# A decoder layer and a second attention layer, each with feed-forward

A Trainium2 kernel in raw Bass, and a series of changes to it. Each change is traced through the code, then its result is given.

For each of eight batches the kernel runs three attention jobs of sixteen heads, A, C and L, in slots of sixteen steps, with dense work placed at fixed steps by `STEPS`. TensorE computes scores, transposes probabilities in `turn` and multiplies by `values`, VectorE takes the row maxima, ScalarE the exponentials, Pool builds masks and finishes layer norms, and SyncE loads inputs and stores results. Scores, row maxima and exponentials are issued `LEAD_S`, `LEAD_M` and `LEAD_E` heads ahead, over rotating score banks, `neg_scores` slots and `probs` slots. The dense stages outside `NO_PSUM` alternate between two PSUM stage banks, whose bank and use number come from `USES`. Ordering between engines is by hand-counted semaphores, whose wait values in the batch loop are linear functions of the loop index.

## The inputs

The reference program's inputs, by name, type and shape:

~~~text
x: float32 [8, 256, 128]
ctx_1024: float32 [8, 256, 128]
fside_1x16xSxS2_0: float32 [1, 16, 256, 256]
mask_BxSxS2_bk1: bool [8, 256, 256]
mask_BxSxS2_bk0: bool [8, 256, 256]
L0_xattn_attn_2d_bias: float32 [1, 16, 256, 256]
L0_xattn_sa_wq: float32 [128, 128]
L0_xattn_sa_bq: float32 [128]
L0_xattn_sa_wk: float32 [128, 128]
L0_xattn_sa_bk: float32 [128]
L0_xattn_sa_wv: float32 [128, 128]
L0_xattn_sa_bv: float32 [128]
L0_xattn_sa_wo: float32 [128, 128]
L0_xattn_sa_bo: float32 [128]
L0_xattn_sa_g: float32 [128]
L0_xattn_sa_b: float32 [128]
L0_xattn_ca_wq: float32 [128, 128]
L0_xattn_ca_bq: float32 [128]
L0_xattn_ca_wk: float32 [128, 128]
L0_xattn_ca_bk: float32 [128]
L0_xattn_ca_wv: float32 [128, 128]
L0_xattn_ca_bv: float32 [128]
L0_xattn_ca_wo: float32 [128, 128]
L0_xattn_ca_bo: float32 [128]
L0_xattn_ca_g: float32 [128]
L0_xattn_ca_b: float32 [128]
L0_xattn_ff_w1: float32 [128, 512]
L0_xattn_ff_b1: float32 [512]
L0_xattn_ff_w2: float32 [512, 128]
L0_xattn_ff_b2: float32 [128]
L0_xattn_ff_g: float32 [128]
L0_xattn_ff_b: float32 [128]
L1_xattn_qn_w: float32 [128]
L1_xattn_qn_b: float32 [128]
L1_xattn_cn_w: float32 [128]
L1_xattn_cn_b: float32 [128]
L1_xattn_n2_w: float32 [128]
L1_xattn_n2_b: float32 [128]
L1_xattn_q_w: float32 [128, 128]
L1_xattn_kv_w: float32 [128, 256]
L1_xattn_proj_w: float32 [128, 128]
L1_xattn_proj_b: float32 [128]
L1_xattn_fc1_w: float32 [128, 512]
L1_xattn_fc1_b: float32 [512]
L1_xattn_fc2_w: float32 [512, 128]
L1_xattn_fc2_b: float32 [128]
~~~

## The kernel

This version passes the check below. Parts that the changes do not touch are left out, as marked.

~~~python
import concourse.bass as bass
from concourse import mybir
from contextlib import ExitStack
B, S, D, H, F = 8, 256, 128, 16, 512
P = 128
HD = D // H
NT = S // P
HG = 4
NG = H // HG
PARTS = 4
EPS = 1e-5
MASKED = -2.0 ** 100
SCALE = {"A": float(D) ** -0.5, "C": float(D) ** -0.5, "L": float(HD) ** -0.5}
WEIGHTS = ["Aq", "Ak", "Av", "Cq", "Ck", "Cv", "Ao", "Co", "Lq", "Lk", "Lv", "Lo"]
W_FF = {"w1": 12 * D, "w2": 12 * D + F, "fc1": 12 * D + 2 * F, "fc2": 12 * D + 3 * F}
W_COLS = 12 * D + 4 * F
COLUMN = {"Aq": 0, "Ak": 1, "Cq": 2, "Ck": 3, "b1": 4, "fc1_b": 8}
N_COLUMN = 12
VECTORS = ["Av_b", "Cv_b", "Ao_b", "Co_b", "Lo_b", "ln_A_g", "ln_A_b", "ln_C_g", "ln_C_b", "ln_F_g", "ln_F_b",
           "ln_Q_g", "ln_Q_b", "ln_K_g", "ln_K_b", "ln_N_g", "ln_N_b", "ff_b2", "fc2_b"]
LEAD_S, LEAD_M, LEAD_E = 3, 2, 1
S_BANKS, T_BANKS = 3, 2
COPY_ON_DVE = (1, 3)
STEPS = {
    "first": {2: [("qk", "C", 1, 0)], 3: [("split", "C", 1, 0)], 4: [("v", "C", 1, 0)], 6: [("sel", "C", 1, 0)],
              7: [("sel", "C", 1, 1)], 8: [("sel", "C", 1, 2)], 9: [("sel", "C", 1, 3)], 12: [("fin", "A", 1, 0)]},
    "C": {0: [("qk", "A", 1, 0)], 1: [("split", "A", 1, 0)], 2: [("v", "A", 1, 0)], 4: [("fin", "A", 0, 1)],
          5: [("sel", "A", 1, 0)], 6: [("oT", "A", 0, 0)], 7: [("sel", "A", 1, 1)], 8: [("oproj", "A", 0, 0)],
          9: [("sel", "A", 1, 2)], 10: [("sel", "A", 1, 3)], 12: [("fin", "C", 0, 0), ("maskA", "A", 1, 0)]},
    "L": {0: [("qk", "C", 1, 0)], 1: [("split", "C", 1, 0)], 2: [("v", "C", 1, 0)], 4: [("fin", "C", 0, 1)],
          5: [("sel", "C", 1, 0)], 6: [("oT", "C", 0, 0), ("resA", "A", 1, 0)], 7: [("sel", "C", 1, 1)],
          8: [("oproj", "C", 0, 0)], 9: [("sel", "C", 1, 2)], 10: [("sel", "C", 1, 3)], 11: [("ffT", "F", 0, 0)],
          12: [("fin", "L", -1, 0)], 13: [("ff1", "F", 0, 0)], 14: [("ff1", "F", 0, 1)]},
    "A": {0: [("ff2", "F", 0, 0)], 1: [("lnK", "K", 0, 0)], 3: [("lnQ", "Q", 0, 0)], 4: [("fin", "L", -1, 1)],
          6: [("oT", "L", -1, 0)], 7: [("lT", "L", 0, 0)], 8: [("oproj", "L", -1, 0)], 9: [("qk", "L", 0, 0)],
          10: [("split", "L", 0, 0), ("v", "L", 0, 0), ("resL", "L", 0, 0)], 12: [("fin", "A", 1, 0), ("maskL", "L", 0, 0)],
          11: [("sel", "L", 0, 0)], 13: [("sel", "L", 0, 1)], 14: [("sel", "L", 0, 2)], 15: [("sel", "L", 0, 3)]},
}
NO_PSUM = ("maskA", "maskL", "resA", "resL", "lnK", "lnQ", "split")
PREPARE = [("qk", 0), ("split", 0), ("v", 0), ("sel", 0), ("sel", 1), ("sel", 2), ("sel", 3)]
def stages(kind, i, h):
    known = isinstance(i, int)
    return [(s, j, i + d, p) for s, j, d, p in STEPS[kind].get(h, []) if not known or 0 <= i + d < B]
def number_stage_banks():
    found, before = {}, [0, 0]
    def segment(uses):
        for n, use in enumerate(uses):
            found[use] = (n % 2, before[n % 2])
            before[n % 2] += 1
    def of(kind, i):
        return [u for h in range(H) for u in stages(kind, i, h) if u[0] not in NO_PSUM]
    segment([(s, "A", 0, p) for s, p in PREPARE if s not in NO_PSUM] + of("first", -1) + of("C", 0) + of("L", 0) + of("A", 0))
    for i in range(1, B - 1):
        segment(of("C", i) + of("L", i) + of("A", i))
    segment(of("C", B - 1) + of("L", B - 1) + of("A", B - 1) + of("L", B) + of("A", B))
    return found
USES = number_stage_banks()
def two_layers(nc: bass.Bass, t_x, t_xT, t_c, t_cT, t_mask_a, t_mask_l, t_bias_a, t_bias_c, t_weights, t_columns,
               t_vectors, t_select, t_identity, t_out):
    f32, f32r, bf16, u8 = mybir.dt.float32, mybir.dt.float32r, mybir.dt.bfloat16, mybir.dt.uint8
    ALU, ACT = mybir.AluOpType, mybir.ActivationFunctionType
    with ExitStack() as ctx:
        def sb(name, shape, dt=f32):
            return ctx.enter_context(nc.sbuf_tensor(name, shape, dt))
        def bank(name):
            return ctx.enter_context(nc.psum_tensor(name, [P, 512], f32))
        def sem(name):
            return ctx.enter_context(nc.semaphore(name))
        bias = {"A": sb("bias_a", [P, H, NT, S]), "C": sb("bias_c", [P, H, NT, S])}
        q_stack = {j: sb(f"q_stack_{j}", [P, NG, S], f32r) for j in "ACL"}
        k_stack = {j: sb(f"k_stack_{j}", [P, NG, S], f32r) for j in "ACL"}
        values = {j: sb(f"values_{j}", [P, NT, H, 32]) for j in "ACL"}
        neg_scores = sb("neg_scores", [P, 4, NT, S])
        neg_max_a = sb("neg_max_a", [P, NT, H])
        neg_max_cl = sb("neg_max_cl", [P, NT, H])
        probs = sb("probs", [P, 2, NT, S])
        probsT = sb("probsT", [P, 2, HG, NT, S])
        headsT = sb("headsT", [P, NG, S])
        sums = sb("sums", [P, NT, H // 2])
        inverse = sb("inverse", [P, NT, H // 2])
        attended = {j: sb(f"attended_{j}", [P, NT, D]) for j in "ACL"}
        attendedT = sb("attendedT", [P, S])
        qk_plain = sb("qk_plain", [P, 2, S])
        qk_high = sb("qk_high", [P, 2, S], f32r)
        qk_low = sb("qk_low", [P, 2, S], f32r)
# ... lines 86 to 88 left out
        select = sb("select", [P, PARTS, NG, P], f32r)
        identity = sb("identity", [P, P])
        identity16 = sb("identity16", [P, P], bf16)
        xT, cT = sb("xT", [P, S]), sb("cT", [P, S])
        x_tok, c_tok = sb("x_tok", [P, NT, D]), sb("c_tok", [P, NT, D])
        mask_a8, mask_l8 = sb("mask_a8", [P, NT, S], u8), sb("mask_l8", [P, NT, S], u8)
        mask_a, mask_l = sb("mask_a", [P, NT, S], bf16), sb("mask_l", [P, NT, S], bf16)
        residual = {j: sb(f"residual_{j}", [P, NT, D]) for j in "ACL"}
        summed = sb("summed", [P, NT, D])
        ff_out = sb("ff_out", [P, NT, D])
# ... lines 99 to 107 left out
        def vec(name):
            return vectors[:, VECTORS.index(name), :]
        def vec2(name):
            return vectors[:, VECTORS.index(name):VECTORS.index(name) + 1, :].broadcast_to([P, NT, D])
        def weight(name):
            n = WEIGHTS.index(name)
            return weights[:, n * D:(n + 1) * D]
# ... lines 115 to 148 left out
        LN_STEPS = {k: 3 * NT + (2 if k == "F" else 1) for k in "ACFQKN"}
        LN_PARTS = {k: 4 if k in "AN" else 3 for k in "ACFQKN"}
        def wait(eng, semaphore, value):
            if not isinstance(value, int) or value > 0:
                eng.wait_ge(semaphore, value)
        def settle(eng, value):
            if not isinstance(value, int):
                eng.nop(nofuse=True)
        OFFSET = {(s, j, p): d for kind in "CLA" for u in STEPS[kind].values() for s, j, d, p in u}
        def normalised(eng, k, b, plus=0):
            wait(eng, ln_done[k], b * LN_PARTS[k] + (3 + plus))
        def use_of(stage, job, b, part):
            if isinstance(b, int):
                return USES[(stage, job, b, part)]
            b2 = 2 + OFFSET[(stage, job, part)]
            at, first = USES[(stage, job, b2, part)]
            _, second = USES[(stage, job, b2 + 1, part)]
            return at, b * (second - first) + (first - b2 * (second - first))
        def stage_taken(eng, stage, job, b, part):
            at, before = use_of(stage, job, b, part)
            wait(eng, stage_read[at], before + 1)
        def stage_full(eng, stage, job, b, part):
            at, before = use_of(stage, job, b, part)
            wait(eng, stage_filled[at], before + 1)
            return stage_bank[at], stage_read[at]
        def stage_free(eng, stage, job, b, part):
            at, before = use_of(stage, job, b, part)
            wait(eng, stage_read[at], before)
            return stage_bank[at], stage_filled[at]
        PER = 3 * H
        def times(t, per=1, plus=0):
            i, c = t
            return i * (PER * per) + (c * per + plus)
        def copies(t, on_dve):
            i, c = t
            mine = [h for h in range(HG) if (h in COPY_ON_DVE) == on_dve]
            return i * (PER // HG * len(mine)) + (c // HG * len(mine) + sum(h <= c % HG for h in mine))
        def group(t):
            i, c = t
            return i * (PER // HG) + c // HG
        def fins_before(t):
            i, c = t
            return i * (PER // (H // 2)) + c // (H // 2)
        def later(t, n):
            return t[0], t[1] + n
        def run_jobs(eng, warm, step):
            def slot(kind, i, job, b, t0, prev, nxt):
                for h in range(H):
                    step(h, kind, i, job, b, t0, prev, nxt)
            warm("A", 0, (0, 0))
            slot("first", -1, "A", 0, (0, 0), None, ("C", 0, (0, 16)))
            slot("C", 0, "C", 0, (0, 16), ("A", (0, 0)), None)
            slot("L", 0, None, 0, None, ("C", (0, 16)), None)
            warm("A", 1, (0, 32))
            slot("A", 0, "A", 1, (0, 32), None, ("C", 1, (1, 0)))
            with eng.Fori(1, B - 1) as i:
                slot("C", i, "C", i, (i, 0), ("A", (i, -16)), ("L", i - 1, (i, 16)))
                slot("L", i, "L", i - 1, (i, 16), ("C", (i, 0)), ("A", i + 1, (i, 32)))
                slot("A", i, "A", i + 1, (i, 32), ("L", (i, 16)), ("C", i + 1, (i, 48)))
            z = B - 1
            slot("C", z, "C", z, (z, 0), ("A", (z, -16)), ("L", z - 1, (z, 16)))
            slot("L", z, "L", z - 1, (z, 16), ("C", (z, 0)), None)
            slot("A", z, None, 0, None, ("L", (z, 16)), None)
            warm("L", z, (z, 32))
            slot("L", z + 1, "L", z, (z, 32), None, None)
            slot("A", z + 1, None, 0, None, ("L", (z, 32)), None)
        def ahead(h, lead, job, b, t0, nxt):
            if job is None:
                return None
            if h + lead < H:
                return job, b, h + lead, later(t0, h + lead)
            if nxt is None:
                return None
            return nxt[0], nxt[1], h + lead - H, later(nxt[2], h + lead - H)
        def last_head(use, t0, prev):
            if use[0] != "fin":
                return None
            return later(t0, H // 2 - 1) if use[3] == 0 else later(prev[1], H - 1)
        block = ctx.enter_context(nc.Block())
        @block.sync
        def _(sp):
            for_w = weights[:, 0:6 * D]
            sp.dma_start(xT[:], t_xT[0]).then_inc(load["xT"], 16)
            sp.dma_start(for_w, t_weights[:, 0:6 * D]).then_inc(constants, 16)
            sp.dma_start(columns[:], t_columns).then_inc(constants, 16)
            sp.dma_start(probsT[:, 0, :, :, :].rearrange("p a b c -> p (a b c)"), t_select).then_inc(constants, 16)
            sp.dma_start(identity[:], t_identity).then_inc(constants, 16)
            sp.dma_start(vectors[:], t_vectors.rearrange("(a n) d -> a n d", a=1)
                         .broadcast_to([P, len(VECTORS), D])).then_inc(constants, 16)
            sp.dma_start(mask_a8[:], t_mask_a[0].rearrange("(t p) k -> p t k", p=P)).then_inc(load["mask_a"], 16)
            sp.dma_start(cT[:], t_cT[0]).then_inc(load["cT"], 16)
            for j, source in (("A", t_bias_a), ("C", t_bias_c)):
                for g in range(NG):
                    for h in range(g * HG, g * HG + HG):
                        sp.dma_start(bias[j][:, h, :, :], source[h].rearrange("(t p) k -> p t k", p=P))\
                            .then_inc(bias_in[j][g], 16)
                if j == "A":
                    sp.dma_start(x_tok[:], t_x[0].rearrange("(t p) d -> p t d", p=P)).then_inc(load["x"], 16)
                    sp.dma_start(weights[:, 6 * D:], t_weights[:, 6 * D:]).then_inc(late_weights, 16)
            def load_batch(i, more):
                if more:
                    wait(sp, split_done["C"], i * 2 + 2)
                    settle(sp, i)
                    sp.dma_start(xT[:], t_xT[i + 1]).then_inc(load["xT"], 16)
                    wait(sp, mask_ready["A"], i + 1)
                    settle(sp, i)
                    sp.dma_start(mask_a8[:], t_mask_a[i + 1].rearrange("(t p) k -> p t k", p=P))\
                        .then_inc(load["mask_a"], 16)
                    wait(sp, res_ready["A"], i + 1)
                    settle(sp, i)
                    sp.dma_start(x_tok[:], t_x[i + 1].rearrange("(t p) d -> p t d", p=P)).then_inc(load["x"], 16)
                    wait(sp, heads_ready, group((i, 0) if not isinstance(i, int) or i > 0 else (0, H)) + 1)
                    settle(sp, i)
                    sp.dma_start(cT[:], t_cT[i + 1]).then_inc(load["cT"], 16)
                wait(sp, ln_steps["K"], i * LN_STEPS["K"])
                settle(sp, i)
                sp.dma_start(c_tok[:], t_c[i].rearrange("(t p) d -> p t d", p=P)).then_inc(load["c"], 16)
                wait(sp, mask_ready["L"], i * 1)
                settle(sp, i)
                sp.dma_start(mask_l8[:], t_mask_l[i].rearrange("(t p) k -> p t k", p=P)).then_inc(load["mask_l"], 16)
            load_batch(0, True)
            with sp.Fori(1, B - 1) as i:
                load_batch(i, True)
            load_batch(B - 1, False)
            with sp.Fori(0, B) as b:
                sp.wait_ge(results_ready, b + 1)
                settle(sp, b)
                sp.dma_start(t_out[b].rearrange("(t p) d -> p t d", p=P), x2[:, b, :, :]).then_inc(stored, 16)
            sp.wait_ge(stored, B * 16)
        @block.tensor
        def _(pe):
            def scores(job, b, h, t):
                g, j = h // HG, h % HG
                out = score_bank[t[1] % S_BANKS]
                if h == 0 and isinstance(b, int):
                    stage_taken(pe, "v", job, b, 0)
                    for n in range(4):
                        stage_taken(pe, "sel", job, b, n)
                if h == 0 and job == "A":
                    wait(pe, mask_ready["A"], b + 1)
                wait(pe, maxima_ready, times(t, NT, -NT * (S_BANKS - 1)))
                if job == "A":
                    pe.matmul(out[:], identity16[:], mask_a[:].rearrange("p t k -> p (t k)"), start=True, stop=False,
                              skip_group_check=True)
                for qt in range(NT):
                    last = pe.matmul(out[:, qt * S:(qt + 1) * S],
                                     q_stack[job][32 * j:32 * j + 32, g, qt * P:(qt + 1) * P],
                                     k_stack[job][32 * j:32 * j + 32, g, :], start=job != "A", stop=True,
                                     skip_group_check=True)
                last.then_inc(scores_ready, 1)
            def turn(h, t):
                out = turn_bank[h % T_BANKS]
                before = later(t, -T_BANKS)
                wait(pe, copied_dve if before[1] % HG in COPY_ON_DVE else copied_act,
                     copies(before, before[1] % HG in COPY_ON_DVE))
                wait(pe, exps_ready, times(t, NT, NT))
                for qt in range(NT):
                    for kt in range(NT):
                        last = pe.transpose(out[:, kt * S + qt * P:kt * S + (qt + 1) * P],
                                            probs[:, h % 2, qt, kt * P:(kt + 1) * P], identity[:])
                last.then_inc(turned, 1)
            def weigh_values(job, g, t):
                n = g % 2
                for on_dve in (False, True):
                    wait(pe, copied_dve if on_dve else copied_act, copies(t, on_dve))
                wait(pe, heads_copied, group(t))
                for kt in range(NT):
                    for j in range(HG):
                        last = pe.matmul(head_bank[32 * j:32 * j + 32, n * S:(n + 1) * S],
                                         values[job][:, kt, g * HG + j, :], probsT[:, n, j, kt, :],
                                         start=kt == 0, stop=kt == NT - 1, skip_group_check=True)
                last.then_inc(heads_ready, 1)
            def dense(use, t_fin):
                stage, job, b, part = use
                if stage in NO_PSUM:
                    return
                if stage == "fin":
                    wait(pe, heads_copied, group(t_fin) + 1)
                elif stage == "oT":
                    if isinstance(b, int) and b == 0:
                        pe.wait_ge(late_weights, 16)
                    stage_taken(pe, "fin", job, b, 1)
                elif stage == "oproj":
                    stage_taken(pe, "oT", job, b, 0)
                elif stage == "qk" and job == "L":
                    stage_taken(pe, "lT", job, b, 0)
                elif stage == "qk":
                    source = "xT" if job == "A" else "cT"
                    wait(pe, load[source], b * 16 + 16)
                elif stage == "sel":
                    wait(pe, split_done[job], b * 2 + 2)
                elif stage == "v" and job == "L":
                    stage_taken(pe, "lT", job, b, 0)
                elif stage == "lT":
                    normalised(pe, "K", b)
                    normalised(pe, "Q", b)
                elif stage == "ffT":
                    normalised(pe, "C", b)
                elif stage == "ff1":
                    stage_taken(pe, "ffT", job, b, 0)
                elif stage == "ff2":
                    stage_taken(pe, "ff1", job, b, 0)
                    stage_taken(pe, "ff1", job, b, 1)
                out, filled = stage_free(pe, *use)
                if stage == "fin":
                    for qt in range(NT):
                        for n in range(2):
                            at = (2 * qt + n) * P
                            last = pe.transpose(out[:, at:at + P], headsT[:, 2 * part + n, qt * P:(qt + 1) * P],
                                                identity[:])
                elif stage == "oT":
                    for qt in range(NT):
# ... lines 361 to 393 left out
                elif stage == "ff2":
                    last = from_hidden(out, "w2")
                last.then_inc(filled, 1)
            def hidden(out, w, part):
                for n in range(2):
                    at = W_FF[w] + (2 * part + n) * P
                    last = pe.matmul(out[:, n * S:(n + 1) * S], weights[:, at:at + P], ffT[:], start=True, stop=True)
                return last
            def from_hidden(out, w):
                for qt in range(NT):
                    for c in range(F // P):
                        at = W_FF[w] + c * D
                        last = pe.matmul(out[:, qt * D:(qt + 1) * D], hiddenT[:, c, qt * P:(qt + 1) * P],
                                         weights[:, at:at + D], start=c == 0, stop=c == F // P - 1)
                return last
            def warm(job, b, t0):
                for h in range(LEAD_S):
                    scores(job, b, h, later(t0, h))
            def step(h, kind, i, job, b, t0, prev, nxt):
                far = ahead(h, LEAD_S, job, b, t0, nxt)
                if far:
                    scores(*far)
                for use in stages(kind, i, h):
                    dense(use, last_head(use, t0, prev))
                if job:
                    turn(h, later(t0, h))
                if h == 1 and prev:
                    weigh_values(prev[0], NG - 1, later(prev[1], H - 1))
                elif h % HG == 1 and h > 1 and job:
                    g = h // HG - 1
                    weigh_values(job, g, later(t0, g * HG + HG - 1))
            pe.wait_ge(constants, 5 * 16)
            pe.wait_ge(const_steps, 4)
            pe.wait_ge(pads_ready, 6)
            for stage, part in PREPARE:
                dense((stage, "A", 0, part), None)
            run_jobs(pe, warm, step)
            def turn_rows(b):
                normalised(pe, "N", b)
                wait(pe, rows_copied, b)
                for qt in range(NT):
                    last = pe.transpose(score_bank[0][:, qt * P:(qt + 1) * P], normed["A"][:, qt, :], identity[:])
                last.then_inc(rows_turned, 1)
            def feed_forward(b, more):
                wait(pe, rows_copied, b + 1)
                for n in range(2):
                    wait(pe, gelus_ready, b * 2 + (n - 1))
                    hidden(stage_bank[n], "fc1", n).then_inc(hidden_ready, 1)
                if more:
                    turn_rows(b + 1)
                wait(pe, gelus_ready, b * 2 + 2)
                wait(pe, results_ready, b)
                from_hidden(score_bank[1], "fc2").then_inc(out_ready, 1)
# ... lines 447 to 452 left out
        def _(dve):
            def maximum(job, b, h, t):
                source = score_bank[t[1] % S_BANKS]
                least = neg_max_a if job == "A" else neg_max_cl
                if job in "AC" and isinstance(b, int) and b == 0 and h % HG == 0:
                    dve.wait_ge(bias_in[job][h // HG], HG * 16)
                if job == "L" and h == 0:
                    wait(dve, mask_ready["L"], b + 1)
                wait(dve, scores_ready, times(t, 1, 1))
                wait(dve, exps_ready, times(t, NT, -3 * NT))
                settle(dve, b)
                for qt in range(NT):
                    dve.tensor_tensor_reduce(
                        out=neg_scores[:, h % 4, qt, :], in0=source[:, qt * S:(qt + 1) * S],
                        in1=mask_l[:, qt, :] if job == "L" else bias[job][:, h, qt, :], scale=-1.0, scalar=3.0e38,
                        op0=ALU.add, op1=ALU.min, accum_out=least[:, qt, h:h + 1]).then_inc(maxima_ready, 1)
            def copy_turned(h, t):
                n = (h // HG) % 2
                wait(dve, turned, times(t, 1, 1))
                wait(dve, heads_ready, group(t) - 1)
                dve.tensor_copy(probsT[:, n, h % HG, :, :].rearrange("p a b -> p (a b)"), turn_bank[h % T_BANKS][:])\
                    .then_inc(copied_dve, 1)
            def layer_norm(k, b, source, first=0):
                done, n = ln_steps[k], b * LN_STEPS[k] + first
                for qt in range(NT):
                    dve.bn_stats(out=stats[k][:, qt, :], in_=source(qt)).then_inc(done, 1)
                for qt in range(NT):
                    dve.wait_ge(done, n + 1 + qt)
                    settle(dve, b)
                    dve.bn_aggr(out=mean_var[k][:, qt, :], in_=stats[k][:, qt, :]).then_inc(done, 1)
                dve.wait_ge(done, n + 2 * NT)
                dve.tensor_scalar(mean_var[k][:, :, 1], mean_var[k][:, :, 1], EPS, None, ALU.add).then_inc(done, 1)
                to = normed["A"] if k == "N" else normed[k]
                for qt in range(NT):
                    dve.scalar_tensor_tensor(out=to[:, qt, :], in0=source(qt), scalar=mean_var[k][:, qt, 0:1],
                                             in1=vec(f"ln_{k}_g"), op0=ALU.subtract, op1=ALU.mult).then_inc(done, 1)
            def dense(use, t_fin):
                stage, job, b, part = use
                if stage == "fin":
# ... lines 492 to 498 left out
                    else:
                        dve.tensor_copy(sums[:], rows[:, :, :, HD]).then_inc(fin_steps, 1)
                    dve.wait_ge(fin_steps, steps + 1)
                    dve.reciprocal(inverse[:], sums[:]).then_inc(fin_steps, 1)
# ... lines 503 to 551 left out
                elif stage == "lnK":
                    dve.wait_ge(load["c"], b * 16 + 16)
                    layer_norm("K", b, lambda qt: c_tok[:, qt, :])
            def warm(job, b, t0):
                for h in range(LEAD_M):
                    maximum(job, b, h, later(t0, h))
            def step(h, kind, i, job, b, t0, prev, nxt):
                far = ahead(h, LEAD_M, job, b, t0, nxt)
                if far:
                    maximum(*far)
                if job and h % HG in COPY_ON_DVE:
                    copy_turned(h, later(t0, h))
                for use in stages(kind, i, h):
                    dense(use, last_head(use, t0, prev))
            dve.wait_ge(constants, 5 * 16)
            dve.tensor_copy(select[:].rearrange("p a g c -> p (a g c)"),
                            probsT[:, 0, :, :, :].rearrange("p a b c -> p (a b c)")).then_inc(const_steps, 1)
            dve.tensor_copy(identity16[:], identity[:]).then_inc(const_steps, 1)
            for job in "AC":
                at = COLUMN[job + "q"]
                dve.tensor_scalar(columns[:, at:at + 1], columns[:, at:at + 1], SCALE[job], None, ALU.mult)\
                    .then_inc(const_steps, 1)
            for stage, part in PREPARE:
                dense((stage, "A", 0, part), None)
            run_jobs(dve, warm, step)
            def norm_rows(b):
                wait(dve, rows_copied, b)
                layer_norm("N", b, lambda qt: x2[:, b, qt, :])
            def add_result(b):
                normalised(dve, "N", b, 1)
                wait(dve, out_ready, b + 1)
                dve.tensor_tensor(x2[:, b, :, :], score_bank[1][:, 0:NT * D].rearrange("p (t d) -> p t d", t=NT),
                                  residual["A"][:], op=ALU.add).then_inc(results_ready, 1)
            stage_taken(dve, "oproj", "L", B - 1, 0)
            norm_rows(0)
            norm_rows(1)
            add_result(0)
            with dve.Fori(1, B - 1) as b:
                norm_rows(b + 1)
                add_result(b)
            add_result(B - 1)
        @block.scalar
        def _(act):
            def exponentials(h, t, job):
                least = neg_max_a if job == "A" else neg_max_cl
                wait(act, turned, times(t, 1, -1))
                for qt in range(NT):
                    wait(act, maxima_ready, times(t, NT, qt + 1))
                    act.activation(probs[:, h % 2, qt, :], neg_scores[:, h % 4, qt, :], ACT.Exp,
                                   bias=least[:, qt, h:h + 1], scale=-1.0).then_inc(exps_ready, 1)
            def copy_turned(h, t):
                n = (h // HG) % 2
                wait(act, turned, times(t, 1, 1))
                wait(act, heads_ready, group(t) - 1)
                act.activation(probsT[:, n, h % HG, :, :].rearrange("p a b -> p (a b)"), turn_bank[h % T_BANKS][:],
                               ACT.Copy).then_inc(copied_act, 1)
            def copy_heads(t, g):
                n = g % 2
                wait(act, heads_ready, group(t) + 1)
                act.activation(headsT[:, g, :], head_bank[:, n * S:(n + 1) * S], ACT.Copy).then_inc(heads_copied, 1)
            def dense(use):
                stage, job, b, part = use
                if stage == "qk":
                    source, read = stage_full(act, *use)
                    if job == "L":
                        act.activation(qk_plain[:, 0, :], source[:, 0:S], ACT.Copy, scale=SCALE[job])
                        act.activation(qk_plain[:, 1, :], source[:, S:2 * S], ACT.Copy).then_inc(read, 1)
                    else:
                        at = COLUMN[job + "q"]
                        act.activation(qk_plain[:, 0, :], source[:, 0:S], ACT.Identity, bias=columns[:, at:at + 1],
                                       scale=SCALE[job])
                        act.activation(qk_plain[:, 1, :], source[:, S:2 * S], ACT.Identity,
                                       bias=columns[:, at + 1:at + 2]).then_inc(read, 1)
                elif stage == "sel" and part % 2 == 0:
                    source, read = stage_full(act, *use)
                    to = (q_stack if part // 2 == 0 else k_stack)[job]
                    act.activation(to[:, 0:2, :].rearrange("p g s -> p (g s)"), source[:], ACT.Copy).then_inc(read, 1)
                elif stage == "v" and job == "L":
                    source, read = stage_full(act, *use)
                    act.activation(values[job][:, :, :, 0:HD],
                                   source[:, 0:NT * D].rearrange("p (t h c) -> p t h c", t=NT, h=H), ACT.Copy)\
                        .then_inc(read, 1)
                elif stage in ("oT", "ffT"):
                    source, read = stage_full(act, *use)
                    act.activation((attendedT if stage == "oT" else ffT)[:], source[:, 0:S], ACT.Copy).then_inc(read, 1)
                elif stage == "lT":
                    source, read = stage_full(act, *use)
                    act.activation(lT[:].rearrange("p a s -> p (a s)"), source[:], ACT.Copy).then_inc(read, 1)
                elif stage == "ff1":
                    source, read = stage_full(act, *use)
                    hidden(source, part, ACT.Relu, "b1").then_inc(read, 1)
            def hidden(source, part, func, bias_name):
                for n in range(2):
                    c = 2 * part + n
                    at = COLUMN[bias_name] + c
                    last = act.activation(hiddenT[:, c, :], source[:, n * S:(n + 1) * S], func,
                                          bias=columns[:, at:at + 1])
                return last
            def warm(job, b, t0):
                exponentials(0, t0, job)
            def step(h, kind, i, job, b, t0, prev, nxt):
                far = ahead(h, LEAD_E, job, b, t0, nxt)
                if far:
                    exponentials(far[2], far[3], far[0])
                if job and h % HG not in COPY_ON_DVE:
                    copy_turned(h, later(t0, h))
                if h == 2 and prev:
                    copy_heads(later(prev[1], H - 1), NG - 1)
                elif h % HG == 2 and h > 2 and job:
                    copy_heads(later(t0, (h // HG - 1) * HG), h // HG - 1)
                for use in stages(kind, i, h):
                    dense(use)
            act.wait_ge(constants, 5 * 16)
            act.wait_ge(const_steps, 4)
            for stage, part in PREPARE:
                dense((stage, "A", 0, part))
            run_jobs(act, warm, step)
            def copy_rows(b):
                wait(act, rows_turned, b + 1)
                act.activation(ffT[:], score_bank[0][:, 0:S], ACT.Copy).then_inc(rows_copied, 1)
            def gelus(b):
                for n in range(2):
                    wait(act, hidden_ready, b * 2 + (n + 1))
                    hidden(stage_bank[n], n, ACT.Gelu, "fc1_b").then_inc(gelus_ready, 1)
# ... lines 676 to 681 left out
        def _(pool):
            def normalise(k, b):
                to = normed["A"] if k == "N" else normed[k]
                n = b * LN_PARTS[k]
                wait(pool, ln_steps[k], b * LN_STEPS[k] + (LN_STEPS[k] - NT))
                pool.tensor_tensor(rstd[k][:], mean_var[k][:, :, 1], minus_half[:], op=ALU.pow).then_inc(ln_done[k], 1)
                wait(pool, ln_done[k], n + 1)
                wait(pool, ln_steps[k], b * LN_STEPS[k] + LN_STEPS[k])
                pool.tensor_tensor(to[:], to[:], rstd[k][:].unsqueeze(2).broadcast_to([P, NT, D]), op=ALU.mult)\
                    .then_inc(ln_done[k], 1)
                wait(pool, ln_done[k], n + 2)
                pool.tensor_tensor(to[:], to[:], vec2(f"ln_{k}_b"), op=ALU.add).then_inc(ln_done[k], 1)
            def dense(use, t_before):
                stage, job, b, part = use
                if stage == "maskA":
                    wait(pool, load["mask_a"], b * 16 + 16)
                    if t_before:
                        wait(pool, scores_ready, times(t_before))
                    settle(pool, b)
                    pool.tensor_scalar(mask_a[:], mask_a8[:], MASKED, None, ALU.mult).then_inc(mask_ready["A"], 1)
                elif stage == "maskL":
                    wait(pool, load["mask_l"], b * 16 + 16)
                    if t_before:
                        wait(pool, maxima_ready, times(t_before, NT))
                    settle(pool, b)
                    pool.tensor_scalar(mask_l[:], mask_l8[:], MASKED, None, ALU.mult).then_inc(mask_ready["L"], 1)
                elif stage == "resA":
                    wait(pool, load["x"], b * 16 + 16)
                    wait(pool, ln_steps["A"], b * LN_STEPS["A"] - 3 * NT)
                    pool.tensor_tensor(residual["A"][:], x_tok[:], vec2("Ao_b"), op=ALU.add).then_inc(res_ready["A"], 1)
                elif stage == "oproj" and job in "AC":
                    normalise(job, b)
                    if job == "A":
                        normalised(pool, "A", b)
                        pool.tensor_tensor(residual["C"][:], normed["A"][:], vec2("Co_b"), op=ALU.add)\
                            .then_inc(ln_done["A"], 1)
                elif stage == "ff2":
                    normalise("F", b)
                elif stage in ("lnQ", "lnK"):
                    normalise(job, b)
                elif stage == "resL":
                    if not isinstance(b, int) or b > 0:
                        stage_taken(pool, "oproj", "L", b - 1, 0)
                    normalised(pool, "F", b)
                    pool.tensor_tensor(residual["L"][:], normed["F"][:], vec2("Lo_b"), op=ALU.add)\
                        .then_inc(res_ready["L"], 1)
            def step(h, kind, i, job, b, t0, prev, nxt):
                for use in stages(kind, i, h):
                    dense(use, later(prev[1], H) if prev else None)
            pool.memset(minus_half[:], -0.5).then_inc(halves_ready, 1)
            pool.wait_ge(halves_ready, 1)
            for n, job in enumerate("ACL"):
                pool.memset(values[job][:], 0.0).then_inc(pads_ready, 1)
                pool.wait_ge(pads_ready, 2 * n + 1)
                pool.memset(values[job][:, :, :, HD:HD + 1], 1.0).then_inc(pads_ready, 1)
            dense(("maskA", "A", 0, 0), None)
            pool.wait_ge(constants, 5 * 16)
            dense(("resA", "A", 0, 0), None)
            run_jobs(pool, lambda *_: None, step)
            def rows(b):
                normalise("N", b)
                wait(pool, results_ready, b)
                pool.tensor_tensor(residual["A"][:], x2[:, b, :, :], vec2("fc2_b"), op=ALU.add)\
                    .then_inc(ln_done["N"], 1)
# ... lines 746 to 748 left out
def selections():
    import numpy as np
    m = np.zeros((P, PARTS, NG, P), np.float32)
    for g in range(NG):
        for j in range(HG):
            for part in range(PARTS):
                for d in range(HD):
                    row, col = (g * HG + j) * HD + d, 32 * j + HD * part + d
                    m[row, part // 2, g, col] = 1.0
                    m[row, 2 + part % 2, g, col] = 1.0
    return m.reshape(P, PARTS * NG * P)
def kernel(**inputs):
# ... lines 761 to 768 left out
    def by_rows(w):
        return w.reshape(F // P, P, D).transpose(1, 0, 2).reshape(P, F)
# ... lines 771 to 789 left out
    for name in arrays:
        arrays[name] = np.ascontiguousarray(arrays[name])
        args.append(nc.dram_tensor("in_" + name, arrays[name].shape, mybir.dt.from_np(arrays[name].dtype),
                                   kind="ExternalInput").ap())
    args.append(nc.dram_tensor("out", (B, S, D), mybir.dt.float32, kind="ExternalOutput").ap())
# ... lines 795 to 798 left out
~~~

## The check

Each version is built for the chip and then run in the instruction-level simulator with its race detector on. The run must end, and the outputs must be finite and agree with the reference within bounds. A version can fail by a data race (a PSUM bank conflict among them), a semaphore race, a deadlock, NaN or inf, wrong values, a read of memory that it has not written, or a refusal by the build. The simulator fills memory that was never written with NaN and refuses most reads of bytes that still belong to an earlier tile.

## Change 1, to the kernel above

This one passes the check and is taken as given; a later change starts from it.

~~~diff
--- before.py
+++ after.py
@@ -648,7 +648,8 @@
                                           bias=columns[:, at:at + 1])
                 return last
             def warm(job, b, t0):
-                exponentials(0, t0, job)
+                for h in range(LEAD_E):
+                    exponentials(h, later(t0, h), job)
             def step(h, kind, i, job, b, t0, prev, nxt):
                 far = ahead(h, LEAD_E, job, b, t0, nxt)
                 if far:
~~~

## Change 2, to the kernel above

~~~diff
--- before.py
+++ after.py
@@ -37,7 +37,7 @@
           11: [("sel", "L", 0, 0)], 13: [("sel", "L", 0, 1)], 14: [("sel", "L", 0, 2)], 15: [("sel", "L", 0, 3)]},
 }
 NO_PSUM = ("maskA", "maskL", "resA", "resL", "lnK", "lnQ", "split")
-PREPARE = [("qk", 0), ("split", 0), ("v", 0), ("sel", 0), ("sel", 1), ("sel", 2), ("sel", 3)]
+PREPARE = [("v", 0), ("qk", 0), ("split", 0), ("sel", 0), ("sel", 1), ("sel", 2), ("sel", 3)]
 def stages(kind, i, h):
     known = isinstance(i, int)
     return [(s, j, i + d, p) for s, j, d, p in STEPS[kind].get(h, []) if not known or 0 <= i + d < B]
~~~

The change moves `("v", 0)` to the front of `PREPARE`, ahead of `qk` and `split`. Two things are to be checked: whether the bank and count that `USES` gives each prepared stage match the order in which every engine walks `PREPARE`, and whether the first TensorE read of `xT` comes after a wait that guarantees `load["xT"]` has reached 16.

`number_stage_banks` begins its first segment with `PREPARE` itself, without `split`. The six uses become `v` on bank 0 and `qk` on bank 1, both with count 0, then `sel` 0 to 3 on banks 0, 1, 0, 1 with counts 1, 1, 2, 2. TensorE, VectorE and ScalarE each walk `for stage, part in PREPARE:` and look the numbers up in `USES`, so ScalarE's `qk` waits for the first fill of bank 1, which is TensorE's `qk`. Each bank still has three uses, so later numbering is unchanged.

TensorE's `v` for A has no load wait of its own, but `pe.wait_ge(constants, 5 * 16)` precedes it. SyncE issues the `xT` DMA before those five, and all six fill 128 partitions. The Trainium skill, "DMA: Bandwidth & Descriptors", spreads such transfers over 16 engines and makes each engine's increment land after its earlier writes. A count of 80 needs every engine's five increments, so `xT` and its 16 have landed. Later `v` stages still follow `qk`, which waits.

Verdict: it passes the check.

Result: the version passed the check.

## Change 3, on top of change 2

~~~diff
--- before.py
+++ after.py
@@ -22,12 +22,12 @@
 S_BANKS, T_BANKS = 3, 2
 COPY_ON_DVE = (1, 3)
 STEPS = {
-    "first": {2: [("qk", "C", 1, 0)], 3: [("split", "C", 1, 0)], 4: [("v", "C", 1, 0)], 6: [("sel", "C", 1, 0)],
+    "first": {2: [("v", "C", 1, 0)], 3: [("qk", "C", 1, 0)], 4: [("split", "C", 1, 0)], 6: [("sel", "C", 1, 0)],
               7: [("sel", "C", 1, 1)], 8: [("sel", "C", 1, 2)], 9: [("sel", "C", 1, 3)], 12: [("fin", "A", 1, 0)]},
-    "C": {0: [("qk", "A", 1, 0)], 1: [("split", "A", 1, 0)], 2: [("v", "A", 1, 0)], 4: [("fin", "A", 0, 1)],
+    "C": {0: [("v", "A", 1, 0)], 1: [("qk", "A", 1, 0)], 2: [("split", "A", 1, 0)], 4: [("fin", "A", 0, 1)],
           5: [("sel", "A", 1, 0)], 6: [("oT", "A", 0, 0)], 7: [("sel", "A", 1, 1)], 8: [("oproj", "A", 0, 0)],
           9: [("sel", "A", 1, 2)], 10: [("sel", "A", 1, 3)], 12: [("fin", "C", 0, 0), ("maskA", "A", 1, 0)]},
-    "L": {0: [("qk", "C", 1, 0)], 1: [("split", "C", 1, 0)], 2: [("v", "C", 1, 0)], 4: [("fin", "C", 0, 1)],
+    "L": {0: [("v", "C", 1, 0)], 1: [("qk", "C", 1, 0)], 2: [("split", "C", 1, 0)], 4: [("fin", "C", 0, 1)],
           5: [("sel", "C", 1, 0)], 6: [("oT", "C", 0, 0), ("resA", "A", 1, 0)], 7: [("sel", "C", 1, 1)],
           8: [("oproj", "C", 0, 0)], 9: [("sel", "C", 1, 2)], 10: [("sel", "C", 1, 3)], 11: [("ffT", "F", 0, 0)],
           12: [("fin", "L", -1, 0)], 13: [("ff1", "F", 0, 0)], 14: [("ff1", "F", 0, 1)]},
@@ -257,8 +257,6 @@
                     wait(sp, res_ready["A"], i + 1)
                     settle(sp, i)
                     sp.dma_start(x_tok[:], t_x[i + 1].rearrange("(t p) d -> p t d", p=P)).then_inc(load["x"], 16)
-                    wait(sp, heads_ready, group((i, 0) if not isinstance(i, int) or i > 0 else (0, H)) + 1)
-                    settle(sp, i)
                     sp.dma_start(cT[:], t_cT[i + 1]).then_inc(load["cT"], 16)
                 wait(sp, ln_steps["K"], i * LN_STEPS["K"])
                 settle(sp, i)
@@ -332,7 +330,7 @@
                     stage_taken(pe, "oT", job, b, 0)
                 elif stage == "qk" and job == "L":
                     stage_taken(pe, "lT", job, b, 0)
-                elif stage == "qk":
+                elif stage == "v" and job != "L":
                     source = "xT" if job == "A" else "cT"
                     wait(pe, load[source], b * 16 + 16)
                 elif stage == "sel":
~~~

The change puts `v` before `qk` and `split` in `STEPS`, moves TensorE's `load[source]` wait from `qk` to `v`, and drops SyncE's `heads_ready` wait before the `cT` reload. Two things are to be checked: whether the remaining waits in `load_batch` follow every read of the old `cT`, and whether each `qk` for A and C follows a `v` that waited for the same batch.

SyncE still passes `wait(sp, split_done["C"], i * 2 + 2)` before reloading `cT`. C now runs `v`, `qk`, `split` in successive steps, and `split` works on `qk_plain`, which ScalarE writes after `qk` fills its bank. TensorE's matmuls complete in program order (the Trainium skill, "TensorE: Matmul & The Clock Gate"), so `v` has read `cT` too. Each `qk` for A or C comes after the same batch's `v`, which waited for `b * 16 + 16`. Both places hold.

`values["A"]` is one buffer for all batches. In the first C slot, step 0 now runs `v` for A, batch 1. It is the seventh fill of stage bank 1, after three in `PREPARE` and three in `"first"`, so VectorE may then write batch 1 into `values["A"]`. Only in step 1 does `if h == 1 and prev:` call `weigh_values("A", 3, (0, 15))`, which reads heads 12 to 15 of batch 0. Its waits, `copied_dve`, `copied_act` and `heads_copied` at 3, concern work issued before that write. Write and read are unordered, and the read can find batch 1.

Verdict: it fails with a data race.

Result: the version failed with a data race.

~~~text
RaceCondition: Single-core race (core 0)
READ(values_A) without proper synchronization with prior op WRITE(values_A) which is DVE instruction #102, but this READ is only synchronized with DVE instructions through #97.
Prior Instruction I-2991 : DVE TensorTensor wait:S[stage_filled1]>=7 out=[dt.float32@values_A_set:[[1024, 128], [32, 32], [1, 8]]] in=[dt.float32@stage_bank1_set:[[512, 128], [1, 256]], dt.float32@vectors_set:[[2432, 128], [0, 2], [1, 128]]] op=AluOpType.add  update:S[stage_read1]++1
Current Instruction I-479 :  PE Matmult wait:S[heads_copied]>=3 out=[dt.float32@head_bank_set+256:[[512, 32], [1, 256]]] in=[dt.float32@probsT_set+2048:[[4096, 128], [1, 256]], dt.float32@values_A_set+384:[[1024, 128], [1, 32]]] start_tensor_calc=True stop_tensor_calc=False tile_size=(128, 32) tile_position=(0, 0) 
~~~

## Change 4, to the kernel above

~~~diff
--- before.py
+++ after.py
@@ -280,10 +280,6 @@
             def scores(job, b, h, t):
                 g, j = h // HG, h % HG
                 out = score_bank[t[1] % S_BANKS]
-                if h == 0 and isinstance(b, int):
-                    stage_taken(pe, "v", job, b, 0)
-                    for n in range(4):
-                        stage_taken(pe, "sel", job, b, n)
                 if h == 0 and job == "A":
                     wait(pe, mask_ready["A"], b + 1)
                 wait(pe, maxima_ready, times(t, NT, -NT * (S_BANKS - 1)))
@@ -320,6 +316,10 @@
                 last.then_inc(heads_ready, 1)
             def dense(use, t_fin):
                 stage, job, b, part = use
+                if stage == "ready":
+                    stage_taken(pe, "v", job, b, 0)
+                    for n in range(4):
+                        stage_taken(pe, "sel", job, b, n)
                 if stage in NO_PSUM:
                     return
                 if stage == "fin":
~~~

The change takes the `stage_taken` waits on `v` and the four `sel` parts out of `scores` and places them in TensorE's `dense` under a stage named `"ready"`. Two things are to be checked: whether some use with stage `"ready"` reaches `dense` wherever those waits are needed, and whether `q_stack` and `k_stack` are fully written before the first `scores` of each job reads them.

TensorE's `dense` receives uses from two sources: `PREPARE`, whose stages are `qk`, `split`, `v` and `sel`, and `stages`, which reads `STEPS`. No tuple in either list carries `"ready"`. The five moved `stage_taken` calls are therefore never issued.

In `PREPARE`, `qk`, `sel` 0 and `sel` 2 use bank 0, and `v`, `sel` 1 and `sel` 3 use bank 1. Filling `sel` 2 waits for two reads of bank 0, and filling `sel` 3 for two of bank 1, so `v` and both halves of `q_stack["A"]` have been taken. The copies of parts 2 and 3, which make up `k_stack["A"]`, are not awaited by TensorE before the first `scores`.

TensorE goes straight to `warm("A", 0, (0, 0))`. Head 0 waits for `mask_ready["A"]` at 1, and its `maxima_ready` value is -4, which `wait` drops. It then reads `k_stack["A"]`, group 0, while ScalarE's copy into `k_stack["A"][:, 0:2, :]` needs only the third fill of bank 0, an earlier TensorE instruction. Read and write are unordered, and head 0 can read keys not yet there.

Verdict: it fails with a data race.

Result: the version failed with a data race.

~~~text
RaceCondition: Single-core race (core 0)
WRITE(k_stack_A) without proper synchronization with prior op READ(k_stack_A) which is PE instruction #23, but this WRITE is only synchronized with PE instructions through #16.
Prior Instruction I-217 :  PE Matmult out=[dt.float32@score_bank0_set+256:[[512, 128], [1, 256]]] in=[dt.float32r@k_stack_A_set:[[1024, 32], [1, 256]], dt.float32r@q_stack_A_set+128:[[1024, 32], [1, 128]]] start_tensor_calc=False stop_tensor_calc=True tile_size=(32, 128) tile_position=(0, 0)  update:S[scores_ready]++1
Current Instruction I-4568 : ACT Activation wait:S[stage_filled0]>=3 out=[dt.float32r@k_stack_A_set:[[1024, 128], [1, 512]]] in=[dt.float32@stage_bank0_set:[[512, 128], [1, 512]], 0, 1, 0] func=ActivationFunctionType.Copy  update:S[stage_read0]++1
~~~

## Change 5, on top of change 1

~~~diff
--- before.py
+++ after.py
@@ -18,8 +18,9 @@
 N_COLUMN = 12
 VECTORS = ["Av_b", "Cv_b", "Ao_b", "Co_b", "Lo_b", "ln_A_g", "ln_A_b", "ln_C_g", "ln_C_b", "ln_F_g", "ln_F_b",
            "ln_Q_g", "ln_Q_b", "ln_K_g", "ln_K_b", "ln_N_g", "ln_N_b", "ff_b2", "fc2_b"]
-LEAD_S, LEAD_M, LEAD_E = 3, 2, 1
+LEAD_S, LEAD_M, LEAD_E = 4, 3, 2
 S_BANKS, T_BANKS = 3, 2
+N_SCORES, N_PROBS = 4, 3
 COPY_ON_DVE = (1, 3)
 STEPS = {
     "first": {2: [("qk", "C", 1, 0)], 3: [("split", "C", 1, 0)], 4: [("v", "C", 1, 0)], 6: [("sel", "C", 1, 0)],
@@ -69,11 +70,11 @@
         bias = {"A": sb("bias_a", [P, H, NT, S]), "C": sb("bias_c", [P, H, NT, S])}
         q_stack = {j: sb(f"q_stack_{j}", [P, NG, S], f32r) for j in "ACL"}
         k_stack = {j: sb(f"k_stack_{j}", [P, NG, S], f32r) for j in "ACL"}
-        values = {j: sb(f"values_{j}", [P, NT, H, 32]) for j in "ACL"}
-        neg_scores = sb("neg_scores", [P, 4, NT, S])
+        values = {j: sb(f"values_{j}", [P, NT, H, HD + 1]) for j in "ACL"}
+        neg_scores = sb("neg_scores", [P, N_SCORES, NT, S])
         neg_max_a = sb("neg_max_a", [P, NT, H])
         neg_max_cl = sb("neg_max_cl", [P, NT, H])
-        probs = sb("probs", [P, 2, NT, S])
+        probs = sb("probs", [P, N_PROBS, NT, S])
         probsT = sb("probsT", [P, 2, HG, NT, S])
         headsT = sb("headsT", [P, NG, S])
         sums = sb("sums", [P, NT, H // 2])
@@ -305,7 +306,7 @@
                 for qt in range(NT):
                     for kt in range(NT):
                         last = pe.transpose(out[:, kt * S + qt * P:kt * S + (qt + 1) * P],
-                                            probs[:, h % 2, qt, kt * P:(kt + 1) * P], identity[:])
+                                            probs[:, t[1] % N_PROBS, qt, kt * P:(kt + 1) * P], identity[:])
                 last.then_inc(turned, 1)
             def weigh_values(job, g, t):
                 n = g % 2
@@ -314,7 +315,7 @@
                 wait(pe, heads_copied, group(t))
                 for kt in range(NT):
                     for j in range(HG):
-                        last = pe.matmul(head_bank[32 * j:32 * j + 32, n * S:(n + 1) * S],
+                        last = pe.matmul(head_bank[32 * j:32 * j + HD + 1, n * S:(n + 1) * S],
                                          values[job][:, kt, g * HG + j, :], probsT[:, n, j, kt, :],
                                          start=kt == 0, stop=kt == NT - 1, skip_group_check=True)
                 last.then_inc(heads_ready, 1)
@@ -423,8 +424,8 @@
                     g = h // HG - 1
                     weigh_values(job, g, later(t0, g * HG + HG - 1))
             pe.wait_ge(constants, 5 * 16)
-            pe.wait_ge(const_steps, 4)
-            pe.wait_ge(pads_ready, 6)
+            pe.wait_ge(const_steps, 5)
+            pe.wait_ge(pads_ready, 3)
             for stage, part in PREPARE:
                 dense((stage, "A", 0, part), None)
             run_jobs(pe, warm, step)
@@ -463,7 +464,7 @@
                 settle(dve, b)
                 for qt in range(NT):
                     dve.tensor_tensor_reduce(
-                        out=neg_scores[:, h % 4, qt, :], in0=source[:, qt * S:(qt + 1) * S],
+                        out=neg_scores[:, t[1] % N_SCORES, qt, :], in0=source[:, qt * S:(qt + 1) * S],
                         in1=mask_l[:, qt, :] if job == "L" else bias[job][:, h, qt, :], scale=-1.0, scalar=3.0e38,
                         op0=ALU.add, op1=ALU.min, accum_out=least[:, qt, h:h + 1]).then_inc(maxima_ready, 1)
             def copy_turned(h, t):
@@ -567,6 +568,7 @@
             dve.tensor_copy(select[:].rearrange("p a g c -> p (a g c)"),
                             probsT[:, 0, :, :, :].rearrange("p a b c -> p (a b c)")).then_inc(const_steps, 1)
             dve.tensor_copy(identity16[:], identity[:]).then_inc(const_steps, 1)
+            dve.memset(head_bank[:], 0.0).then_inc(const_steps, 1)
             for job in "AC":
                 at = COLUMN[job + "q"]
                 dve.tensor_scalar(columns[:, at:at + 1], columns[:, at:at + 1], SCALE[job], None, ALU.mult)\
@@ -594,10 +596,10 @@
         def _(act):
             def exponentials(h, t, job):
                 least = neg_max_a if job == "A" else neg_max_cl
-                wait(act, turned, times(t, 1, -1))
+                wait(act, turned, times(t, 1, 1 - N_PROBS))
                 for qt in range(NT):
                     wait(act, maxima_ready, times(t, NT, qt + 1))
-                    act.activation(probs[:, h % 2, qt, :], neg_scores[:, h % 4, qt, :], ACT.Exp,
+                    act.activation(probs[:, t[1] % N_PROBS, qt, :], neg_scores[:, t[1] % N_SCORES, qt, :], ACT.Exp,
                                    bias=least[:, qt, h:h + 1], scale=-1.0).then_inc(exps_ready, 1)
             def copy_turned(h, t):
                 n = (h // HG) % 2
@@ -663,7 +665,7 @@
                 for use in stages(kind, i, h):
                     dense(use)
             act.wait_ge(constants, 5 * 16)
-            act.wait_ge(const_steps, 4)
+            act.wait_ge(const_steps, 5)
             for stage, part in PREPARE:
                 dense((stage, "A", 0, part))
             run_jobs(act, warm, step)
@@ -731,9 +733,7 @@
                     dense(use, later(prev[1], H) if prev else None)
             pool.memset(minus_half[:], -0.5).then_inc(halves_ready, 1)
             pool.wait_ge(halves_ready, 1)
-            for n, job in enumerate("ACL"):
-                pool.memset(values[job][:], 0.0).then_inc(pads_ready, 1)
-                pool.wait_ge(pads_ready, 2 * n + 1)
+            for job in "ACL":
                 pool.memset(values[job][:, :, :, HD:HD + 1], 1.0).then_inc(pads_ready, 1)
             dense(("maskA", "A", 0, 0), None)
             pool.wait_ge(constants, 5 * 16)
~~~

The change raises the three leads by one, rotates `probs` over three slots and `neg_scores` over four by `t[1]`, narrows `values` to `HD + 1` columns and zeroes `head_bank` once. Two things are to be checked: whether the `turned` and `exps_ready` waits free each slot before its rewrite, and whether `head_bank` rows outside the narrower matmuls hold zeros whenever `copy_heads` reads them.

Let n be 48·i + c. As 48 divides by 3 and 4, head n holds `probs` slot n mod 3 and `neg_scores` slot n mod 4 in every batch. `exponentials` waits for `turned` at n - 2, which counts the transposes through head n - 3, the slot's last holder. `maximum` waits for `exps_ready` at 2n - 6, both activations of every head through n - 4, again the last holder. `warm` issues exponentials 0 and 1, and step n issues n + 2, so each head counts once. In step n the three leading calls need the turn of n - 1, the exponentials of n - 1 and the maximum of n + 1, all from earlier steps, so no circle forms.

The `head_bank` memset is one of five `const_steps`, and TensorE waits for 5. Each matmul writes nine rows from 32j. The Trainium skill, "PSUM — Partial Sum Buffer", says a starting matmul clears bits, not data, and leaves a quadrant's inactive partitions untouched. Rows 32j + 9 to 32j + 31 therefore stay zero for `copy_heads`. Column `HD` of `values` is set to one before `pads_ready` reaches 3.

Verdict: it passes the check.

Result: the version passed the check.

## Change 6, to the kernel above

~~~diff
--- before.py
+++ after.py
@@ -18,8 +18,9 @@
 N_COLUMN = 12
 VECTORS = ["Av_b", "Cv_b", "Ao_b", "Co_b", "Lo_b", "ln_A_g", "ln_A_b", "ln_C_g", "ln_C_b", "ln_F_g", "ln_F_b",
            "ln_Q_g", "ln_Q_b", "ln_K_g", "ln_K_b", "ln_N_g", "ln_N_b", "ff_b2", "fc2_b"]
-LEAD_S, LEAD_M, LEAD_E = 3, 2, 1
+LEAD_S, LEAD_M, LEAD_E = 4, 3, 2
 S_BANKS, T_BANKS = 3, 2
+N_SCORES, N_PROBS = 4, 3
 COPY_ON_DVE = (1, 3)
 STEPS = {
     "first": {2: [("qk", "C", 1, 0)], 3: [("split", "C", 1, 0)], 4: [("v", "C", 1, 0)], 6: [("sel", "C", 1, 0)],
~~~

The change raises `LEAD_S`, `LEAD_M` and `LEAD_E` by one each and defines `N_SCORES` and `N_PROBS`, leaving all other code as it was. Two things are to be checked: whether the two `probs` slots and four `neg_scores` slots, under their present waits, suffice for the longer leads, and whether ScalarE's `warm` and `ahead` together issue `exponentials` for every head.

In step n ScalarE now issues head n + 2 into `probs` slot n mod 2, after `wait(act, turned, times(t, 1, -1))`, which is n + 1 transposed heads, so head n has left the slot. VectorE's `maximum` for head n + 3 waits for `exps_ready` at 2n, both exponentials of every head through n - 1, the last holder of that `neg_scores` slot. The slots suffice, provided that each head adds its two counts in turn.

ScalarE's `warm` is `exponentials(0, t0, job)`, head 0 alone. Step 0 calls `ahead(0, 2, ...)`, which returns head 2, so head 1 of the first A job is issued by neither.

Head 0 brings `exps_ready` to 2, and TensorE turns it. Head 2 then passes its wait for `turned` at 1, writes `probs` slot 0 and brings `exps_ready` to 4. That is the value `turn` wants for head 1, so TensorE transposes `probs[:, 1]`, which has never been written. All four transposes carry its NaN fill into `turn_bank[1]`, all 128 × 512 elements.

Verdict: it produces NaN or inf.

Result: the version produced NaN or inf.

~~~text
NonfiniteError: turn_bank1 has 65536 nan elements, 100%
~~~

## Change 7, on top of change 5

~~~diff
--- before.py
+++ after.py
@@ -460,7 +460,7 @@
                 if job == "L" and h == 0:
                     wait(dve, mask_ready["L"], b + 1)
                 wait(dve, scores_ready, times(t, 1, 1))
-                wait(dve, exps_ready, times(t, NT, -3 * NT))
+                wait(dve, exps_ready, times(t, NT, NT - N_SCORES * NT))
                 settle(dve, b)
                 for qt in range(NT):
                     dve.tensor_tensor_reduce(
@@ -665,7 +665,7 @@
                 for use in stages(kind, i, h):
                     dense(use)
             act.wait_ge(constants, 5 * 16)
-            act.wait_ge(const_steps, 5)
+            act.wait_ge(const_steps, 4)
             for stage, part in PREPARE:
                 dense((stage, "A", 0, part))
             run_jobs(act, warm, step)
@@ -733,7 +733,9 @@
                     dense(use, later(prev[1], H) if prev else None)
             pool.memset(minus_half[:], -0.5).then_inc(halves_ready, 1)
             pool.wait_ge(halves_ready, 1)
-            for job in "ACL":
+            for n, job in enumerate("ACL"):
+                pool.memset(values[job][:], 0.0).then_inc(pads_ready, 1)
+                pool.wait_ge(pads_ready, 2 * n + 1)
                 pool.memset(values[job][:, :, :, HD:HD + 1], 1.0).then_inc(pads_ready, 1)
             dense(("maskA", "A", 0, 0), None)
             pool.wait_ge(constants, 5 * 16)
~~~

The change expresses `maximum`'s `exps_ready` offset through `N_SCORES`, lowers ScalarE's `const_steps` wait to 4, and restores the zero memsets of `values` with their `pads_ready` increments. Two things are to be checked: whether ScalarE's reads of `columns` still follow every scaling step, and whether TensorE's `pads_ready` wait for 3 suffices to order all `values` memsets before the copies and matmuls using them.

With `NT` 2 and `N_SCORES` 4, the offset `NT - N_SCORES * NT` is -6, which equals `-3 * NT`. VectorE raises `const_steps` five times, and the scaling of the C column is the fifth, which ScalarE's wait for 4 does not cover. ScalarE reads a scaled column only in `qk`, after `stage_full`. That fill is a TensorE matmul issued behind `pe.wait_ge(const_steps, 5)`, so both scalings precede every such read.

Pool now raises `pads_ready` six times: zeros and ones for A, then C, then L. The Trainium skill, "GPSIMD Engine Reference", has each core finish its share of one instruction before the next, and an instruction complete when all eight cores have. A count of 3 thus covers both memsets of `values["A"]`, which the `PREPARE` `v` fills.

The other memsets precede `maskA` in Pool's order. TensorE's first `scores` waits for `mask_ready["A"]` at 1, so all six are complete before it. The `v` stages of C and L and every `weigh_values` come later on TensorE, and the copies into `values` wait for those fills.

Verdict: it passes the check.

Result: the version passed the check.
